# A change to a kernel

A Trainium2 kernel in raw Bass for eight cores. Each change is traced through the code before it is run; then its result is given, and at the end why.

## The inputs

From the reference program:

~~~python
kernel_name = 'mk_prb_d1_jaxref_r4_2d4126'
~~~

The reference program's inputs, by name, type and shape, before any split over the cores:

~~~text
L0_attn_x: float32 [8, 512, 256]
L0_attn_W_q: float32 [256, 256]
L0_attn_b_q: float32 [256]
L0_attn_W_k: float32 [256, 256]
L0_attn_b_k: float32 [256]
L0_attn_W_v: float32 [256, 256]
L0_attn_b_v: float32 [256]
L0_attn_W_o: float32 [256, 256]
L0_attn_b_o: float32 [256]
L0_attn_rel_k_table: float32 [5, 16]
L0_attn_rel_v_table: float32 [5, 16]
L0_ffn_W_r: float32 [256, 256]
L0_ffn_W_k: float32 [256, 256]
L0_ffn_W_v: float32 [256, 256]
L0_ffn_mu_r: float32 [256]
L0_ffn_mu_k: float32 [256]
~~~

## The kernel

This version passes the check below. Parts that the changes do not touch are left out, as marked.

~~~python
from contextlib import ExitStack
import numpy as np
import concourse.bass as bass
from concourse import mybir
F32 = mybir.dt.float32
F16 = mybir.dt.float16
ALU = mybir.AluOpType
AX = mybir.AxisListType
ACT = mybir.ActivationFunctionType
CORES = 8
P = 128
SEQ, E = 512, 256
HEADS, HD = 16, 16
CH = E // P
TB = SEQ // P
GROUP = 4
NG = HEADS // GROUP
PAIRS = HEADS // 2
SCALE = 0.25
M_UNIT = 64.0
TWO_UNITS = float(np.full(2, M_UNIT, np.float16).view(np.float32)[0])
MASKED = -1e30
EPS = 1e-5
M_ROW = 3 * HD
APART = 64
KEY_AT = [768, 0, 512, 384]
HEAD_COLS = 1280
STACK_ROWS = 64
SETS = [(pair, 1) for pair in range(PAIRS)]
SET_OF = list(range(PAIRS))
EARLY_SETS = 2
SHIFT = 112
(B_Q, B_K, B_V, REL_0, REL_1, REL_2, MU_R, MU_K, REL_V0) = range(0, 18, 2)
COLS = 18
WARM_UP = 12
STEPS = 64
LAST = 112
FIRST_FILL = 24
FILLS = [[(0, 0)], [(3, 384), (1, 0)], [(2, 0)]]
FILL_AT = [0, 3, 6]
EXP_AT = [0, 1, 3, 4, 6]
PV_AT = {0: 0, 2: 1, 3: 3, 5: 2}
PV_ORDER = [0, 1, 3, 2]
PE_AT = {
    1: [("proj", 0, 1, 0)], 3: [("proj", 0, 1, 1)], 5: [("proj", 1, 1, 0)], 7: [("proj", 1, 1, 1)],
    9: [("pairs", 0, 0)], 10: [("pairs", 0, 1)], 11: [("pairs", 0, 2)], 12: [("pairs", 0, 3), ("v", 0)],
    13: [("v", 1)], 14: [("v", 2)], 16: [("v", 4)], 17: [("v", 5)], 18: [("v", 6)],
    15: [("v", 3), ("m", 0)], 19: [("v", 7)], 20: [("m", 1)],
    21: [("pairs", 1, 0)], 22: [("pairs", 1, 1)], 23: [("pairs", 1, 2)], 24: [("pairs", 1, 3)],
    26: [("m", 2)], 34: [("m", 3)], 42: [("m", 4)], 52: [("m", 5)], 58: [("m", 6)], 66: [("m", 7), ("gate", 0)],
    27: [("ffn_k", 0, 0)], 28: [("ffn_k", 0, 1)], 32: [("ffn_k", 1, 0)], 33: [("ffn_k", 1, 1)],
    49: [("heads", 0)], 67: [("heads", 1)], 81: [("heads", 2)],
    68: [("gate", 1), ("gate", 2)], 70: [("gate", 3)], 72: [("gate", 4)], 73: [("gate", 5)],
    74: [("gate", 6)], 75: [("gate", 7)],
    76: [("ffn_v", 0)], 78: [("ffn_v", 1)], 79: [("ffn_v", 2)], 80: [("ffn_v", 3)], 82: [("ffn_v", 4)],
    84: [("yT", 0)], 85: [("ffn_v", 5)],
    95: [("ffn_v", 6), ("ffn_v", 7), ("heads", 3)], 96: [("o", 0)], 97: [("yT", 1)], 98: [("o", 1)],
    99: [("o", 2)], 100: [("o", 3)],
}
ACT_AT = {
    4: [("take_k", 1)], 6: [("mask_pair", 2)], 8: [("take_q", 1), ("take_k_near", 1)],
    10: [("band", 0), ("mask_pair", 3)],
    16: [("m_row", 0), ("band_exp", 0), ("v", 0)],
    19: [("v", 1)], 21: [("m_row", 1), ("band_exp", 1)],
    25: [("band", 1)],
    27: [("m_row", 2)], 28: [("band_exp", 2)], 29: [("relu", 0)], 34: [("relu", 1)],
    35: [("m_row", 3)], 36: [("band_exp", 3)],
    43: [("m_row", 4)], 44: [("band_exp", 4)], 47: [("oT", 0)], 53: [("m_row", 5)], 54: [("band_exp", 5)],
    59: [("m_row", 6)], 60: [("band_exp", 6)], 63: [("oT", 1)], 67: [("m_row", 7)], 68: [("band_exp", 7)],
    76: [("tanh", 0)], 77: [("tanh", 1)], 80: [("oT", 2)],
    88: [("yT", 0)], 94: [("oT", 3)], 98: [("yT", 1)],
}
DVE_AT = {
    12: [("beside", 0, 0)], 13: [("beside", 0, 1), ("settle", 0)], 14: [("shift", 0)], 16: [("settle", 1)], 17: [("shift", 1)],
    24: [("settle", 2)], 25: [("shift", 2)], 27: [("beside", 1, 0)], 28: [("beside", 1, 1)],
    32: [("settle", 3)], 33: [("shift", 3)],
    30: [("square", 0)], 35: [("square", 1)],
    40: [("settle", 4)], 41: [("shift", 4)],
    48: [("settle", 5)], 49: [("shift", 5)],
    50: [("denom", 0)], 52: [("invert", 0)], 53: [("normalise", 0)],
    56: [("settle", 6)], 57: [("shift", 6)],
    64: [("settle", 7), ("shift", 7)],
    72: [("denom", 1)], 74: [("invert", 1)], 75: [("normalise", 1)],
    84: [("denom", 2)], 86: [("invert", 2)], 87: [("normalise", 2)], 88: [("ffn", 0)],
    99: [("denom", 3)], 100: [("invert", 3)], 101: [("normalise", 3)], 102: [("yT_end",)], 103: [("ffn", 1)],
    104: [("out", 0)], 105: [("out", 1)],
}
def mixer_block(nc, x, w_qk_in, w_rest_in, cols_in_dram, rows_in_dram, out):
    with ExitStack() as ctx:
        def sb(name, shape, dt=F32):
            return ctx.enter_context(nc.sbuf_tensor(name, shape, dt))
        def sem(name):
            return ctx.enter_context(nc.semaphore(name))
        x_nat = sb("x_nat", [P, TB, E])
        w_qk = sb("w_qk", [P, 2, CH, E])
        w_rest = sb("w_rest", [P, 5, CH, E])
        cols = sb("cols", [P, COLS])
        rows = sb("rows", [P, E + 3 * HD])
        w_v, w_o = w_rest[:, 0], w_rest[:, 4]
        b_o_all = rows[:, 0:E]
# ... lines 101 to 119 left out
        q_pair = sb("q_pair", [P, 4, SEQ], F16)
        q_stack = sb("q_stack", [P, PAIRS, SEQ], F16)
        k_stack = sb("k_stack", [P, PAIRS, SEQ], F16)
        split_q = [nc.dram_tensor(f"split_q{c}", (2 * P, SEQ), F16, kind="Internal").ap() for c in range(CH)]
        split_k = [nc.dram_tensor(f"split_k{c}", (2 * P, SEQ), F16, kind="Internal").ap() for c in range(CH)]
        band = [sb(f"band{c}", [P, TB, 2, 8]) for c in range(CH)]
        beside = [sb(f"beside{c}", [P, TB, 8]) for c in range(CH)]
        mx = [sb(f"mx{s}", [P, 2 * n, TB]) for s, (_, n) in enumerate(SETS)]
        m16 = [sb(f"m16_{s}", [P, 2 * n, TB], F16) for s, (_, n) in enumerate(SETS)]
        mT = [sb(f"mT{s}", [2 * n * TB, P], F16) for s, (_, n) in enumerate(SETS)]
        band_arg = sb("band_arg", [P, 2, HEADS, TB])
        band_exp = sb("band_exp", [P, 2, HEADS, TB])
        band_sum = [sb(f"band_sum{g}", [P, GROUP, TB]) for g in range(NG)]
        band_a, band_b = sb("band_a", [P, TB, GROUP, HD]), sb("band_b", [P, TB, GROUP, HD])
        band_v = [sb(f"band_v{g}", [P, TB, GROUP, HD]) for g in range(NG)]
        v0 = sb("v0", [P, TB, HEADS, 2 * HD])
        v_own, v_next, v_prev = (sb(n, [P, TB, E]) for n in ("v_own", "v_next", "v_prev"))
        oT = [sb(f"oT{g}", [P, SEQ]) for g in range(NG)]
        denom, inv = ([sb(f"{n}{g}", [P, TB, GROUP]) for g in range(NG)] for n in ("denom", "inv"))
        num = [sb(f"num{g}", [P, TB, GROUP, HD]) for g in range(NG)]
        y = xn
        yT = sb("yT", [P, CH, SEQ])
        dx, xr, xk = (sb(n, [P, CH, SEQ]) for n in ("dx", "xr", "xk"))
        ffn_act = sb("ffn_act", [P, CH, SEQ])
        gate = dx[:, :, :].rearrange("p c n -> p (c n)").rearrange("p (t n) -> p t n", n=E)
        w_sum = sb("w_sum", [P, TB, E])
        result = w_sum
        probs = [sb(f"probs{i}", [P, GROUP, HEAD_COLS]) for i in (1, 0)][::-1]
        qf, kf = sb("qf", [P, CH, SEQ]), sb("kf", [P, CH, SEQ])
        k_own, k_prev = sb("k_own", [P, CH, SEQ]), sb("k_prev", [P, CH, SEQ])
        band_prod = sb("band_prod", [P, CH, 2, SEQ])
        def psum(name, *shape):
            return ctx.enter_context(nc.psum_tensor(name, [P, *shape], F32))
        bank = [psum(f"bank{i}", SEQ) for i in range(3)]
        fill_banks = psum("fill_banks", 3, SEQ)
        bank += [fill_banks[:, i, :] for i in range(3)] + [psum(f"bank{i}", SEQ) for i in (6, 7)]
        max_bank, fill_bank, o_bank, turn = bank[0:3], bank[3:6], bank[6], bank[7]
        xn_bank = {(0, 0): bank[6], (1, 0): bank[7], (0, 1): bank[5], (1, 1): bank[1]}
        proj_bank = {(0, 0): bank[4], (1, 0): bank[5], (0, 1): bank[6], (1, 1): bank[7]}
        ffn_k_bank, gate_bank, ffn_v_bank, attn_bank, y_bank = (
            (o_bank, o_bank), (bank[0], bank[1]), (bank[2], bank[0]), (bank[1], bank[2]), (bank[3], turn))
        x_in = [sem(f"x_in{j}") for j in range(2)]
        w_in = [sem(f"w_{n}_in") for n in ("k", "q", "v", "ffn_o")]
        stack_ends, ones_ready = sem("stack_ends"), sem("ones_ready")
        cols_in, rows_in = sem("cols_in"), sem("rows_in")
        warm_ready, ident_ready, consts_ready, cols_ready, rows_ready = (
            sem(n) for n in ("warm_ready", "ident_ready", "consts_ready", "cols_ready", "rows_ready"))
        stats_made, aggr_made, roots_made, rstd_made, xn_made, xn_turned = (
            sem(n) for n in ("stats_made", "aggr_made", "roots_made", "rstd_made", "xn_made", "xn_turned"))
        xf_act, xf_dve = sem("xf_act"), sem("xf_dve")
        proj_made = [sem("k_made"), sem("q_made")]
        kh_made, kf_made, qf_made, qh_made, q_masked, q_masked_act = (
            sem(n) for n in ("kh_made", "kf_made", "qf_made", "qh_made", "q_masked", "q_masked_act"))
        k_near_made = sem("k_near_made")
        low_made, split_stored, stack_loaded = sem("low_made"), [], []
        for c in range(CH):
            split_stored.append([sem(f"stored_{n}{c}") for n in ("kh", "qh", "kl", "ql")])
            stack_loaded.append(sem(f"stack_loaded{c}"))
        prod_made, pairs_summed, band_taken, beside_made = (
            sem(n) for n in ("prod_made", "pairs_summed", "band_taken", "beside_made"))
        max_scored = [sem("first_max_scored"), sem("second_max_scored")]
        max_taken, m_rounded, m_turned, m_copied, band_shifted, band_exped = (
            sem(n) for n in ("max_taken", "m_rounded", "m_turned", "m_copied", "band_shifted",
                             "band_exped"))
        m_row = [sem(f"m_row{s}") for s in range(len(SETS))]
        v_made, v_taken, v_sides_made, v_shifted = (
            sem(n) for n in ("v_made", "v_taken", "v_sides_made", "v_shifted"))
        scored = [sem("first_scored"), sem("second_scored")]
        probs_made, probs_masked, o_added, o_taken = (
            sem(n) for n in ("probs_made", "probs_masked", "o_added", "o_taken"))
        band_step, band_values, heads_turned, heads_taken, denom_made, inv_made, y_made = (
            sem(n) for n in ("band_step", "band_values", "heads_turned", "heads_taken", "denom_made", "inv_made",
                             "y_made"))
        y_turned, yT_stored, yT_end_stored, attn_made, summed = (
            sem(n) for n in ("y_turned", "yT_stored", "yT_end_stored", "attn_made", "summed"))
        dx_made, xk_made, xr_made, ffn_k_made, relu_made, squared, gate_made, tanh_made = (
            sem(n) for n in ("dx_made", "xk_made", "xr_made", "ffn_k_made", "relu_made", "squared", "gate_made",
                             "tanh_made"))
        ffn_v_made, ffn_taken, residual_made, ffn_added = (
            sem(n) for n in ("ffn_v_made", "ffn_taken", "residual_made", "ffn_added"))
        out_stored = sem("out_stored")
        def heads_of(s):
            first, n = SETS[s]
            return 2 * first, 2 * (first + n)
        def in_chunk(s):
            lo, hi = heads_of(s)
            return lo // 8, slice(lo % 8, lo % 8 + hi - lo)
        block = ctx.enter_context(nc.Block())
        @block.sync
        def _(sp):
            x_rows = x.rearrange("(t p) e -> p t e", p=P)
            for j in range(2):
                sp.dma_start(x_nat[:, 2 * j:2 * j + 2, :], x_rows[:, 2 * j:2 * j + 2, :]).then_inc(x_in[j], 16)
            for n in (1, 0):
                sp.dma_start(w_qk[:, n], w_qk_in[:, n]).then_inc(w_in[n], 16)
            sp.dma_start(cols[:, :], cols_in_dram).then_inc(cols_in, 16)
            sp.dma_start(rows[:, :], rows_in_dram).then_inc(rows_in, 16)
            sp.wait_ge(x_in[0], 16)
            sp.wait_ge(x_in[1], 16)
            sp.dma_start(w_rest[:, 0:1], w_rest_in[:, 0:1]).then_inc(w_in[2], 16)
            sp.wait_ge(w_in[0], 16)
            sp.wait_ge(w_in[1], 16)
            sp.dma_start(w_rest[:, 1:5], w_rest_in[:, 1:5]).then_inc(w_in[3], 16)
            def store(c, n, src, dst, half, ready, value):
                sp.wait_ge(ready, value)
                sp.dma_start(dst[c][P * half:P * (half + 1), :], src[:, c, :]).then_inc(split_stored[c][n], 16)
            def load(c, stored, stack, src, slab, first, halves):
                for n in stored:
                    sp.wait_ge(split_stored[c][n], 16)
                rows = src[c].rearrange("(l b e i) t -> b l e (i t)", l=2, b=2, i=4)
                for b in range(2):
                    at = APART * b + HD * slab
                    sp.dma_start(stack[at:at + HD * halves, 4 * c:4 * c + 4, :].rearrange("p i t -> p (i t)"),
                                 rows[b, first:first + halves]).then_inc(stack_loaded[c], 16)
            def stores(c):
                store(c, 0, kh, split_k, 0, kh_made, c + 1)
                store(c, 1, qh, split_q, 0, qh_made, c + 1)
                store(c, 2, kl, split_k, 1, low_made, 2 * c + 1)
                store(c, 3, ql, split_q, 1, low_made, 2 * c + 2)
            def loads(c):
                load(c, (0,), k_stack, split_k, 0, 0, 1)
                load(c, (1,), q_stack, split_q, 2, 0, 1)
                load(c, (0, 2), k_stack, split_k, 1, 0, 2)
                load(c, (1, 3), q_stack, split_q, 0, 0, 2)
            def store_m(s):
                sp.wait_ge(m_copied, s + 1)
                sp.dma_start(q_stack[M_ROW::APART, s, :].rearrange("b (t q) -> b t q", q=P),
                             mT[s][:, :]).then_inc(m_row[s], 16)
            sp.wait_ge(stack_ends, 2)
            stores(0)
            loads(0)
            stores(1)
            loads(1)
            store_m(EARLY_SETS)
            sp.wait_ge(v_sides_made, 2)
            sp.wait_ge(consts_ready, 5)
            sp.dma_start(v_prev[1:SHIFT + 1, :, :], v_next[0:SHIFT, :, :]).then_inc(v_shifted, 16)
            sp.dma_start(v_prev[SHIFT + 1:P, :, :], v_next[SHIFT:P - 1, :, :]).then_inc(v_shifted, 16)
            sp.dma_start(v_prev[0:1, 1:TB, :], v_next[P - 1:P, 0:TB - 1, :]).then_inc(v_shifted, 16)
            for s in range(EARLY_SETS + 1, len(SETS)):
                store_m(s)
            out_rows = out.rearrange("(t p) e -> p t e", p=P)
            for j in range(2):
                sp.wait_ge(summed, j + 1)
                sp.dma_start(out_rows[:, 2 * j:2 * j + 2, :], result[:, 2 * j:2 * j + 2, :]).then_inc(out_stored, 16)
            sp.wait_ge(out_stored, 32)
        @block.gpsimd
        def _(pool):
# ... lines 268 to 300 left out
            def low_halves(c):
                for whole, high, low, made, high_made in ((kf, kh, kl, kf_made, kh_made), (qf, qh, ql, qf_made, qh_made)):
                    pool.wait_ge(made, c + 1)
                    pool.wait_ge(high_made, c + 1)
                    nc.gpsimd.tensor_tensor(low[:, c, :], whole[:, c, :], high[:, c, :], ALU.subtract).then_inc(low_made, 1)
            def band_products(c):
                pool.wait_ge(k_near_made, 2 * c + 2)
                pool.wait_ge(qf_made, c + 1)
                nc.gpsimd.tensor_tensor(band_prod[:, c, 0, :], k_own[:, c, :], qf[:, c, :], ALU.mult)
                nc.gpsimd.tensor_tensor(band_prod[:, c, 1, 1:SEQ], k_prev[:, c, 0:SEQ - 1], qf[:, c, 1:SEQ],
                                        ALU.mult).then_inc(prod_made, 1)
            def value_sides(dst, rel):
                wide = [P, TB * HEADS, HD]
                nc.gpsimd.tensor_tensor(dst[:, :, :].rearrange("p t (h d) -> p (t h) d", d=HD),
                                        v0[:, :, :, 0:HD].rearrange("p t h d -> p (t h) d"),
                                        rel[:, :].unsqueeze(1).to_broadcast(wide), ALU.add).then_inc(v_sides_made, 2)
            def mask(pair, j, fills):
                pool.wait_ge(probs_made, fills)
                width = P if j == TB - 1 else P + 1
                part = probs[pair // 2 % 2][:, 2 * (pair % 2):2 * (pair % 2) + 2, KEY_AT[j]:KEY_AT[j] + width]
                nc.gpsimd.affine_select(out=part, in_=part, compare_op=ALU.is_ge, fill=0.0, base=-2,
                                        pattern=[[0, 2], [1, width]], channel_multiplier=-1).then_inc(probs_masked, 1)
            def mask_pair(pair):
                for j, fills in ((0, 2), (1, 4), (3, 4), (2, 5)):
                    mask(pair, j, 5 * pair + fills)
# ... lines 326 to 345 left out
            def residual(j):
                w = slice(2 * j, 2 * j + 2)
                nc.gpsimd.tensor_tensor(w_sum[:, w, :], x_nat[:, w, :], b_o_all.unsqueeze(1).to_broadcast([P, 2, E]),
                                        ALU.add).then_inc(residual_made, 1)
            def add_ffn(j):
                w = slice(2 * j, 2 * j + 2)
                pool.wait_ge(ffn_taken, j + 1)
                pool.wait_ge(residual_made, j + 1)
                nc.gpsimd.tensor_tensor(w_sum[:, w, :], w_sum[:, w, :], gate[:, w, :], ALU.add).then_inc(ffn_added, 1)
            residual(0)
            residual(1)
# ... lines 357 to 378 left out
        def _(act):
# ... lines 380 to 386 left out
            for j in range(2):
                act.wait_ge(xn_turned, j + 1)
                at = 1 + 2 * P * j
                nc.scalar.activation(xf[:, 0, at:at + 2 * P], xn_bank[0, j][:, 0:2 * P], ACT.Copy).then_inc(xf_act, 1)
            def take_k(c):
                act.wait_ge(proj_made[0], c + 1)
                act.wait_ge(cols_ready, 6)
                for dst, made in ((kh, kh_made), (kf, kf_made)):
                    nc.scalar.activation(dst[:, c, :], proj_bank[0, c][:, :], ACT.Identity,
                                         bias=k_bias[:, c:c + 1]).then_inc(made, 1)
            def take_k_near(c):
                for dst, bias in ((k_own, k_own_bias), (k_prev, k_prev_bias)):
                    nc.scalar.activation(dst[:, c, :], proj_bank[0, c][:, :], ACT.Identity,
                                         bias=bias[:, c:c + 1]).then_inc(k_near_made, 1)
            def take_q(c):
                act.wait_ge(proj_made[1], c + 1)
                act.wait_ge(cols_in, 16)
                for dst, made in ((qh, qh_made), (qf, qf_made)):
                    nc.scalar.activation(dst[:, c, :], proj_bank[1, c][:, :], ACT.Identity,
                                         bias=cols[:, B_Q + c:B_Q + c + 1]).then_inc(made, 1)
            def take_band(c):
                act.wait_ge(pairs_summed, c + 1)
                nc.scalar.activation(band[c][:, :, :, :].rearrange("p t a h -> p (t a h)"), turn[:, 0:2 * 8 * TB],
                                     ACT.Copy).then_inc(band_taken, 1)
            def mask_pair(i):
                nc.scalar.activation(q_pair[:, i, :], qh[:, 0, :], ACT.Copy, scale=pair_ones[:, i:i + 1]).then_inc(q_masked_act, 1)
            def take_v(j):
                act.wait_ge(v_made, j + 1)
                nc.scalar.activation(v0[:, 2 * j:2 * j + 2, :, 0:HD], fill_bank[j][:, :].rearrange("p (t h d) -> p t h d", t=2, d=HD),
                                     ACT.Copy).then_inc(v_taken, 1)
            def take_m(s):
                lo, hi = heads_of(s)
                act.wait_ge(m_turned, s + 1)
                nc.scalar.activation(mT[s][:, :], turn[0:(hi - lo) * TB, 0:P // 2].bitcast(F16), ACT.Copy).then_inc(m_copied, 1)
                if s < EARLY_SETS:
                    act.wait_ge(m_copied, s + 1)
                    nc.scalar.dma_start(q_stack[M_ROW::APART, s, :].rearrange("b (t q) -> b t q", q=P),
                                        mT[s][:, :]).then_inc(m_row[s], 16)
            def exp_band(s):
                lo, hi = heads_of(s)
                act.wait_ge(band_shifted, s + 1)
                nc.scalar.activation(band_exp[:, :, lo:hi, :], band_arg[:, :, lo:hi, :], ACT.Exp,
                                     scale=SCALE).then_inc(band_exped, 1)
            def take_oT(g):
                act.wait_ge(o_added, g + 1)
                nc.scalar.activation(oT[g][:, :], o_bank[:, :], ACT.Copy).then_inc(o_taken, 1)
            def take_yT(c):
                act.wait_ge(y_turned, 2 + c)
                tokens = slice(0, SEQ // (1 + c))
                nc.scalar.activation(yT[:, c, tokens], y_bank[1 - c][:, tokens], ACT.Identity, bias=v_bias[:, c:c + 1]).then_inc(yT_stored, 1)
            def relu(c):
                act.wait_ge(ffn_k_made, c + 1)
                nc.scalar.activation(ffn_act[:, c, :], ffn_k_bank[c][:, :], ACT.Relu, scale=0.5).then_inc(relu_made, 1)
            def tanh(j):
                act.wait_ge(gate_made, j + 1)
                nc.scalar.activation(gate[:, 2 * j:2 * j + 2, :].rearrange("p t n -> p (t n)"), gate_bank[j][:, :],
                                     ACT.Tanh, scale=0.5).then_inc(tanh_made, 1)
            def exp_fill(pair, f):
                g, first = pair // 2, 2 * (pair % 2)
                if f == 0 and pair % 2 == 0 and g >= 2:
                    act.wait_ge(o_added, g - 1)
                if f == 4:
                    act.wait_ge(scored[0], 3 * pair + 3)
                    act.wait_ge(scored[1], 3 * pair + 3)
                    dst = probs[g % 2][:, first:first + 2, KEY_AT[2]:KEY_AT[2] + 2 * P]
                    src = fill_banks[:, 1:3, 0:2 * P]
                else:
                    b, j = f % 2, f // 2
                    act.wait_ge(scored[b], 3 * pair + 1 + j)
                    dst, src = probs[g % 2][:, first + b, KEY_AT[j]:KEY_AT[j] + SEQ], fill_bank[f % 3][:, :]
                nc.scalar.activation(dst, src, ACT.Exp, scale=SCALE).then_inc(probs_made, 1)
            jobs = dict(take_k=take_k, take_k_near=take_k_near, take_q=take_q, band=take_band, mask_pair=mask_pair, v=take_v, m_row=take_m,
                        band_exp=exp_band, oT=take_oT, yT=take_yT, relu=relu, tanh=tanh)
            take_q(0)
            take_k(0)
            take_k_near(0)
            act.wait_ge(ones_ready, 2)
            act.wait_ge(qh_made, 1)
            mask_pair(1)
            for n in range(LAST):
                for job, *args in ACT_AT.get(n, ()):
                    jobs[job](*args)
                pair, at = (n - FIRST_FILL) // 8, (n - FIRST_FILL) % 8
                if 0 <= pair < PAIRS and at in EXP_AT:
                    exp_fill(pair, EXP_AT.index(at))
        @block.vector
        def _(dve):
            dve.wait_ge(ident_ready, 2)
            by_channel = ident[:, :].rearrange("p (b d i) -> p i b d", b=2, i=4)
            nc.vector.tensor_reduce(head_ones[:, :].rearrange("p (i b) -> p i b", b=2), by_channel, AX.X, ALU.add).then_inc(ones_ready, 1)
            nc.vector.tensor_reduce(pair_ones[:, :], by_channel, AX.XY, ALU.add).then_inc(ones_ready, 1)
            for j in range(2):
                dve.wait_ge(x_in[j], 16)
                for t in (2 * j, 2 * j + 1):
                    last = nc.vector.bn_stats(stats[:, t, :], x_nat[:, t, :])
                last.then_inc(stats_made, 1)
                dve.wait_ge(stats_made, j + 1)
                for t in (2 * j, 2 * j + 1):
                    last = nc.vector.bn_aggr(mean_var[:, t, :], stats[:, t, :])
                last.then_inc(aggr_made, 1)
# ... lines 487 to 494 left out
            for j in range(2):
                dve.wait_ge(xn_turned, j + 1)
                at = 1 + 2 * P * j
                nc.vector.tensor_copy(xf[:, 1, at:at + 2 * P], xn_bank[1, j][:, 0:2 * P]).then_inc(xf_dve, 1)
            def mix(c, dst, rest, made):
                dve.wait_ge(dx_made, c + 1)
                nc.vector.scalar_tensor_tensor(dst[:, c, :], dx[:, c, :], rest[:, c:c + 1], xf[:, c, 1:SEQ + 1], ALU.mult,
                                               ALU.add).then_inc(made, 1)
# ... lines 503 to 514 left out
            def near_max(c, step):
                if step == 0:
                    dve.wait_ge(band_taken, c + 1)
                    made = nc.vector.tensor_tensor(beside[c][:, :, :], band[c][:, :, 0, :], band[c][:, :, 1, :], ALU.max)
                else:
                    dve.wait_ge(beside_made, 2 * c + 1)
                    made = nc.vector.tensor_scalar(beside[c][:, :, :], beside[c][:, :, :], -1.0 / M_UNIT, None, ALU.mult)
                made.then_inc(beside_made, 1)
            def settle(s):
                c, eight = in_chunk(s)
                first, n = SETS[s]
                dve.wait_ge(max_taken, 8 * (first + n))
                dve.wait_ge(beside_made, 2 * c + 2)
                nc.vector.scalar_tensor_tensor(m16[s][:, :, :], mx[s][:, :, :], -1.0 / M_UNIT,
                                               beside[c][:, :, eight].rearrange("p t h -> p h t"),
                                               ALU.mult, ALU.min).then_inc(m_rounded, 1)
            def shift_band(s):
                c, eight = in_chunk(s)
                lo, hi = heads_of(s)
                dve.wait_ge(m_rounded, s + 1)
                for a in range(2):
                    last = nc.vector.scalar_tensor_tensor(band_arg[:, a, lo:hi, :], m16[s][:, :, :], M_UNIT,
                                                          band[c][:, :, a, eight].rearrange("p t h -> p h t"),
                                                          ALU.mult, ALU.add)
                last.then_inc(band_shifted, 1)
            def take_heads(g):
                src = turn[:, :].rearrange("p (t h d) -> p t h d", t=TB, h=GROUP)
                dve.wait_ge(heads_turned, g + 1)
                dve.wait_ge(band_values, g + 1)
                nc.vector.tensor_tensor(denom[g][:, :, :], src[:, :, :, HD], band_sum[g][:, :, :].rearrange("p h t -> p t h"),
                                        ALU.add).then_inc(denom_made, 1)
                nc.vector.tensor_tensor(num[g][:, :, :, :], src[:, :, :, 0:HD], band_v[g][:, :, :, :],
                                        ALU.add).then_inc(heads_taken, 1)
            def invert(g):
                dve.wait_ge(denom_made, g + 1)
                nc.vector.reciprocal(inv[g][:, :, :], denom[g][:, :, :]).then_inc(inv_made, 1)
            def normalise(g):
                dve.wait_ge(inv_made, g + 1)
                dve.wait_ge(heads_taken, g + 1)
                nc.vector.tensor_tensor(y[:, :, GROUP * g * HD:GROUP * (g + 1) * HD].rearrange("p t (h d) -> p t h d", d=HD),
                                        num[g][:, :, :, :], inv[g][:, :, :].unsqueeze(3).to_broadcast([P, TB, GROUP, HD]),
                                        ALU.mult).then_inc(y_made, 1)
            def take_yT_end():
                dve.wait_ge(y_turned, 4)
                tokens = slice(SEQ // 2, SEQ)
                nc.vector.tensor_scalar(yT[:, 1, tokens], turn[:, tokens], v_bias[:, 1:2], None, ALU.add).then_inc(yT_end_stored, 1)
            def square(c):
                dve.wait_ge(relu_made, c + 1)
                nc.vector.scalar_tensor_tensor(ffn_act[:, c, :], ffn_k_bank[c][:, :], 0.0, ffn_act[:, c, :], ALU.max,
                                               ALU.mult).then_inc(squared, 1)
            def take_ffn(j):
                dve.wait_ge(ffn_v_made, j + 1)
                dve.wait_ge(tanh_made, j + 1)
                half = gate[:, 2 * j:2 * j + 2, :].rearrange("p t n -> p (t n)")
                nc.vector.scalar_tensor_tensor(half, half, 1.0, ffn_v_bank[j][:, :], ALU.add, ALU.mult).then_inc(ffn_taken, 1)
            def take_out(j):
                dve.wait_ge(attn_made, j + 1)
                dve.wait_ge(ffn_added, j + 1)
                w = slice(2 * j, 2 * j + 2)
                nc.vector.tensor_tensor(result[:, w, :].rearrange("p t n -> p (t n)"), attn_bank[j][:, :],
                                        w_sum[:, w, :].rearrange("p t n -> p (t n)"), ALU.add).then_inc(summed, 1)
            jobs = dict(beside=near_max, settle=settle, shift=shift_band, denom=take_heads, invert=invert,
                        normalise=normalise, yT_end=take_yT_end, square=square, ffn=take_ffn, out=take_out)
            for n in range(LAST):
                if n < STEPS:
# ... lines 580 to 583 left out
                    nc.vector.tensor_tensor_reduce(out=max_bank[n % 3][:, 0:width], in0=max_bank[n % 3][:, 0:width],
                                                   in1=key_mask[:, SEQ - width:SEQ], scale=1.0, scalar=MASKED,
                                                   op0=ALU.add, op1=ALU.max,
                                                   accum_out=mx[s][:, 2 * (pair - SETS[s][0]) + b, qb:qb + 1]).then_inc(max_taken, 1)
                for job, *args in DVE_AT.get(n, ()):
                    jobs[job](*args)
        @block.tensor
        def _(pe):
# ... lines 592 to 603 left out
            pe.wait_ge(xf_dve, 2)
            def project(n, c, ci):
                if ci == 0 and c == 0:
                    pe.wait_ge(w_in[n], 16)
                last = nc.tensor.matmul(proj_bank[n, c][:, :], w_qk[:, n, ci, P * c:P * (c + 1)], xf[:, ci, 1:SEQ + 1],
                                        start=(ci == 0), stop=(ci == CH - 1))
                if ci == CH - 1:
                    last.then_inc(proj_made[n], 1)
            def values(i):
                t, ci = i // CH, i % CH
                if i == 0:
                    pe.wait_ge(w_in[2], 16)
                    pe.wait_ge(k_near_made, 2)
                    pe.wait_ge(qf_made, 1)
                last = nc.tensor.matmul(fill_bank[t // 2][:, E * (t % 2):E * (t % 2 + 1)], xf[:, ci, 1 + P * t:1 + P * (t + 1)],
                                        w_v[:, ci, :], start=(ci == 0), stop=(ci == CH - 1))
                if i % 4 == 3:
                    last.then_inc(v_made, 1)
            def sum_pairs(c, t):
                if t == 0:
                    pe.wait_ge(prod_made, c + 1)
                    pe.wait_ge(consts_ready, 3)
                    pe.wait_ge(ones_ready, 2)
                    pe.wait_ge(*TURN_FREE["pairs", c])
                for a in range(2):
                    at = 8 * (2 * t + a)
                    last = nc.tensor.matmul(turn[:, at:at + 8], band_prod[:, c, a, P * t:P * (t + 1)], head_ones[:, 0:8],
                                            start=True, stop=True)
                if t == TB - 1:
                    last.then_inc(pairs_summed, 1)
            TURN_FREE = {
                ("m", 0): (band_taken, 1), ("m", 1): (m_copied, 1), ("m", 2): (band_taken, 2), ("m", 3): (m_copied, 3),
                ("m", 4): (m_copied, 4), ("m", 5): (heads_taken, 1), ("m", 6): (m_copied, 6), ("m", 7): (m_copied, 7),
                ("pairs", 0): (qf_made, 2), ("pairs", 1): (m_copied, 2), ("heads", 0): (m_copied, 5), ("heads", 1): (m_copied, 8),
                ("heads", 2): (heads_taken, 2), ("y", 0): (heads_taken, 3), ("heads", 3): (yT_stored, 1), ("y", 1): (heads_taken, 4),
            }
            def turn_m(s):
                n = SETS[s][1]
                pe.wait_ge(m_rounded, s + 1)
                pe.wait_ge(*TURN_FREE["m", s])
                if s == 0:
                    pe.wait_ge(ident_ready, 3)
                nc.tensor.transpose(turn[0:2 * n * TB, 0:P // 2].bitcast(F16), m16[s][:, :, :].rearrange("p h t -> p (h t)"),
                                    ident16[:, :]).then_inc(m_turned, 1)
            def turn_heads(g):
                pe.wait_ge(o_taken, g + 1)
                pe.wait_ge(*TURN_FREE["heads", g])
                for t in range(TB):
                    last = nc.tensor.transpose(turn[:, P * t:P * (t + 1)], oT[g][:, P * t:P * (t + 1)], ident[:, :])
                last.then_inc(heads_turned, 1)
            def turn_y(c):
                pe.wait_ge(y_made, 2 * c + 2)
                for j in range(2):
                    if c == 1 and j == 0:
                        pe.wait_ge(probs_made, 5 * PAIRS - 1)
                    else:
                        pe.wait_ge(*TURN_FREE["y", c])
                    for t in (2 * j, 2 * j + 1):
                        last = nc.tensor.transpose((y_bank[0] if c == 1 and j == 0 else turn)[:, P * t:P * (t + 1)],
                                                   y[:, t, P * c:P * (c + 1)], ident[:, :])
                    last.then_inc(y_turned, 1)
            def ffn_keys(c, ci):
                if ci == 0:
                    pe.wait_ge(*((k_near_made, 4) if c == 0 else (squared, 1)))
                    pe.wait_ge(xk_made, CH)
                    pe.wait_ge(w_in[3], 16)
                last = nc.tensor.matmul(ffn_k_bank[c][:, :], w_rest[:, 1, ci, P * c:P * (c + 1)], xk[:, ci, :],
                                        start=(ci == 0), stop=(ci == CH - 1))
                if ci == CH - 1:
                    last.then_inc(ffn_k_made, 1)
            def gates(i):
                t, ci = i // CH, i % CH
                if i == 0:
                    pe.wait_ge(xr_made, CH)
                    pe.wait_ge(max_taken, STEPS)
                last = nc.tensor.matmul(gate_bank[t // 2][:, E * (t % 2):E * (t % 2 + 1)],
                                        xr[:, ci, P * t:P * (t + 1)], w_rest[:, 2, ci, :], start=(ci == 0), stop=(ci == CH - 1))
                if i % 4 == 3:
                    last.then_inc(gate_made, 1)
            def ffn_values(i):
                t, ci = i // CH, i % CH
                if i == 0:
                    pe.wait_ge(squared, 2)
                if i == 4:
                    pe.wait_ge(tanh_made, 1)
                last = nc.tensor.matmul(ffn_v_bank[t // 2][:, E * (t % 2):E * (t % 2 + 1)],
                                        ffn_act[:, ci, P * t:P * (t + 1)], w_rest[:, 3, ci, :], start=(ci == 0), stop=(ci == CH - 1))
                if i % 4 == 3:
                    last.then_inc(ffn_v_made, 1)
            def project_out(i):
                ci, j = i // 2, i % 2
                if ci == 0:
                    pe.wait_ge(*((tanh_made, 2) if j == 0 else (ffn_taken, 1)))
                if j == 0:
                    pe.wait_ge(yT_stored, ci + 1)
                elif ci == 1:
                    pe.wait_ge(yT_end_stored, 1)
                for t in (2 * j, 2 * j + 1):
                    last = nc.tensor.matmul(attn_bank[j][:, E * (t % 2):E * (t % 2 + 1)], yT[:, ci, P * t:P * (t + 1)],
                                            w_o[:, ci, :], start=(ci == 0 and t % 2 == 0), stop=(ci == CH - 1),
                                            skip_group_check=True)
                if ci == CH - 1:
                    last.then_inc(attn_made, 1)
            def max_scores(n):
                pair, qb = n // 8, TB - 1 - n % 8 // 2
                qs, ks = slice(P * qb, P * (qb + 1)), slice(0, P * (qb + 1))
                if n == 0:
                    pe.wait_ge(kh_made, 1)
                if n == STEPS // 2:
                    pe.wait_ge(stack_loaded[1], 16 * 8)
                if n < STEPS // 2 and n % 8 == 0:
                    pe.wait_ge(*((q_masked, 1) if pair == 0 else (q_masked_act, pair)))
                for b in range(2):
                    if n + b >= 3:
                        pe.wait_ge(max_taken, n + b - 2)
                    if pair < 4:
                        rows = slice(APART * b, APART * (b + 1))
                        query, keys = q_pair[rows, pair, qs], kh[rows, 0, ks]
                    else:
                        rows = slice(APART * b, APART * b + M_ROW)
                        query, keys = q_stack[rows, pair, qs], k_stack[rows, pair, ks]
                    nc.tensor.matmul(max_bank[(n + b) % 3][:, ks], query, keys, start=True, stop=True).then_inc(max_scored[b], 1)
            def fill(pair, f):
                if f == 0:
                    pe.wait_ge(stack_loaded[pair // 4], 16 * 8)
                    pe.wait_ge(m_row[pair], 16)
                    if pair == 0:
                        pe.wait_ge(v_taken, 2)
                if pair > 0 or f > 0:
                    pe.wait_ge(probs_made, 5 * pair + f if f == 0 else 5 * pair + f + 1)
                for j, col in FILLS[f]:
                    for b in range(2):
                        rows = slice(APART * b, APART * b + STACK_ROWS)
                        last = nc.tensor.matmul(fill_bank[(2 * f + b) % 3][:, col:col + SEQ - P * j],
                                                k_stack[rows, pair, P * j:P * (j + 1)], q_stack[rows, pair, P * j:SEQ],
                                                start=True, stop=True)
                        if (j, col) == FILLS[f][-1]:
                            last.then_inc(scored[b], 1)
            def weigh_values(g, j):
                pe.wait_ge(probs_masked, 8 * g + 5 + PV_ORDER.index(j))
                if j == PV_ORDER[0]:
                    if g == 0:
                        pe.wait_ge(squared, 2)
                        pe.wait_ge(consts_ready, 4)
                    else:
                        pe.wait_ge(o_taken, g)
                for i in range(GROUP):
                    last = nc.tensor.matmul(o_bank[32 * i:32 * (i + 1), P * j:SEQ], v0[:, j, GROUP * g + i, :],
                                            probs[g % 2][:, i, KEY_AT[j]:KEY_AT[j] + SEQ - P * j], start=(j == PV_ORDER[0]),
                                            stop=(j == PV_ORDER[-1]), skip_group_check=True)
                if j == PV_ORDER[-1]:
                    last.then_inc(o_added, 1)
            jobs = dict(proj=project, v=values, pairs=sum_pairs, m=turn_m, heads=turn_heads, yT=turn_y,
                        ffn_k=ffn_keys, gate=gates, ffn_v=ffn_values, o=project_out)
            for n, c, ci in ((1, 0, 0), (1, 0, 1), (0, 0, 0), (0, 0, 1)):
                project(n, c, ci)
            for n in range(LAST):
                if n < STEPS and n % 2 == 0:
                    max_scores(n)
                pair, at = (n - FIRST_FILL) // 8, (n - FIRST_FILL) % 8
                if 0 <= pair < PAIRS and at in FILL_AT:
                    fill(pair, FILL_AT.index(at))
                g, at = (n - FIRST_FILL) // 16 - 1, (n - FIRST_FILL) % 16
                if 0 <= g < NG and at in PV_AT:
                    weigh_values(g, PV_AT[at])
                for job, *args in PE_AT.get(n, ()):
                    jobs[job](*args)
def kernel(L0_attn_x, L0_attn_W_q, L0_attn_b_q, L0_attn_W_k, L0_attn_b_k, L0_attn_W_v, L0_attn_b_v, L0_attn_W_o,
           L0_attn_b_o, L0_attn_rel_k_table, L0_attn_rel_v_table, L0_ffn_W_r, L0_ffn_W_k, L0_ffn_W_v, L0_ffn_mu_r,
           L0_ffn_mu_k):
    import concourse.bacc as bacc
    from concourse.bass_utils import run_bass_kernel_spmd
    def by_channel(w):
        return np.asarray(w).reshape(CH, P, E).transpose(1, 0, 2)
    def column(v):
        return np.asarray(v).reshape(CH, P).T
    apart = np.arange(E).reshape(CH, PAIRS // CH, 2, HD).transpose(0, 2, 3, 1).reshape(-1)
    w_qk = np.stack([by_channel(np.asarray(L0_attn_W_k)[:, apart]), by_channel(np.asarray(L0_attn_W_q)[:, apart])], axis=1)
    w_rest = np.stack([by_channel(L0_attn_W_v), by_channel(np.asarray(L0_ffn_W_k).T), by_channel(np.asarray(L0_ffn_W_r).T),
                       by_channel(np.asarray(L0_ffn_W_v).T), by_channel(L0_attn_W_o)], axis=1)
    rel_k = [np.tile(np.asarray(L0_attn_rel_k_table)[r], HEADS)[apart] for r in range(3)]
    cols = np.concatenate([column(v) for v in (np.asarray(L0_attn_b_q)[apart], np.asarray(L0_attn_b_k)[apart], L0_attn_b_v, *rel_k, L0_ffn_mu_r, L0_ffn_mu_k,
                                              np.tile(np.asarray(L0_attn_rel_v_table)[0], HEADS))], axis=1)
    row = np.concatenate([np.asarray(L0_attn_b_o), np.asarray(L0_attn_rel_v_table)[0:3].reshape(-1)])
    rows = np.broadcast_to(row, (P, row.size))
    shared = {n: np.ascontiguousarray(a) for n, a in (("w_qk_dram", w_qk), ("w_rest_dram", w_rest), ("cols_dram", cols), ("rows_dram", rows))}
    x = np.asarray(L0_attn_x)
    nc = bacc.Bacc("TRN2", target_bir_lowering=False, num_devices=CORES, dynamic_dma_scratch_size=4096)
    args = [nc.dram_tensor("x_dram", (SEQ, E), F32, kind="ExternalInput").ap()]
    args += [nc.dram_tensor(n, a.shape, F32, kind="ExternalInput").ap() for n, a in shared.items()]
    args.append(nc.dram_tensor("out_dram", (SEQ, E), F32, kind="ExternalOutput").ap())
    mixer_block(nc, *args)
    run = run_bass_kernel_spmd(nc, [{"x_dram": np.ascontiguousarray(x[b]), **shared} for b in range(CORES)],
                               core_ids=list(range(CORES)))
    return np.stack([run.results[b]["out_dram"] for b in range(CORES)])
~~~

## The check

Each version is built for the chip and then run in the instruction-level simulator with its race detector on. The run must end, and the outputs must be finite and agree with the reference within bounds. A version can fail by a data race, a semaphore race, a deadlock, NaN or inf, wrong values, a read of memory that it has not written, or a refusal by the build. The simulator fills memory that was never written with NaN and refuses most reads of bytes that still belong to an earlier tile. The race detector takes semaphore waits and drains, with what follows from them, as order. Queue order serves between TensorE's matmuls and transposes, except in the row-tile case below; on another engine it does not order a compute instruction's write after an earlier compute instruction's read, whatever the distance. It also counts as data races, when nothing orders them, two engines on one PSUM bank and 32-partition quadrant, reads included; two matmuls from different row tiles of one tiling mode into one bank and quadrant; and two Pool instructions in which different Q7 cores both read or both write the same 16 partitions, the cores being counted from each operand's start partition. A wait on an engine's compute instruction covers its earlier compute instructions. Most reads of SBUF or PSUM bytes last written under another tensor's name are refused, padding included.

## Change 1, to the kernel above

~~~diff
--- before.py
+++ after.py
@@ -35,54 +35,51 @@
 WARM_UP = 12
 STEPS = 64
 LAST = 112
-FIRST_FILL = 24
+FILL_FIRST = [24, 31, 38, 45, 52, 58, 64, 70]
+PV_FIRST = [40, 54, 66, 78]
 FILLS = [[(0, 0)], [(3, 384), (1, 0)], [(2, 0)]]
 FILL_AT = [0, 3, 6]
 EXP_AT = [0, 1, 3, 4, 6]
-PV_AT = {0: 0, 2: 1, 3: 3, 5: 2}
+PV_AT = [0, 2, 3, 5]
 PV_ORDER = [0, 1, 3, 2]
 PE_AT = {
     1: [("proj", 0, 1, 0)], 3: [("proj", 0, 1, 1)], 5: [("proj", 1, 1, 0)], 7: [("proj", 1, 1, 1)],
     9: [("pairs", 0, 0)], 10: [("pairs", 0, 1)], 11: [("pairs", 0, 2)], 12: [("pairs", 0, 3), ("v", 0)],
-    13: [("v", 1)], 14: [("v", 2)], 16: [("v", 4)], 17: [("v", 5)], 18: [("v", 6)],
-    15: [("v", 3), ("m", 0)], 19: [("v", 7)], 20: [("m", 1)],
-    21: [("pairs", 1, 0)], 22: [("pairs", 1, 1)], 23: [("pairs", 1, 2)], 24: [("pairs", 1, 3)],
-    26: [("m", 2)], 34: [("m", 3)], 42: [("m", 4)], 52: [("m", 5)], 58: [("m", 6)], 66: [("m", 7), ("gate", 0)],
-    27: [("ffn_k", 0, 0)], 28: [("ffn_k", 0, 1)], 32: [("ffn_k", 1, 0)], 33: [("ffn_k", 1, 1)],
-    49: [("heads", 0)], 67: [("heads", 1)], 81: [("heads", 2)],
-    68: [("gate", 1), ("gate", 2)], 70: [("gate", 3)], 72: [("gate", 4)], 73: [("gate", 5)],
-    74: [("gate", 6)], 75: [("gate", 7)],
-    76: [("ffn_v", 0)], 78: [("ffn_v", 1)], 79: [("ffn_v", 2)], 80: [("ffn_v", 3)], 82: [("ffn_v", 4)],
-    84: [("yT", 0)], 85: [("ffn_v", 5)],
-    95: [("ffn_v", 6), ("ffn_v", 7), ("heads", 3)], 96: [("o", 0)], 97: [("yT", 1)], 98: [("o", 1)],
-    99: [("o", 2)], 100: [("o", 3)],
+    13: [("v", 1)], 14: [("v", 2)], 15: [("v", 3), ("m", 0)], 16: [("v", 4)], 17: [("v", 5)], 18: [("v", 6)], 19: [("v", 7)],
+    20: [("m", 1), ("ffn_k", 0, 0)], 21: [("pairs", 1, 0)], 22: [("pairs", 1, 1)], 23: [("pairs", 1, 2)], 24: [("ffn_k", 0, 1)],
+    25: [("pairs", 1, 3)], 27: [("m", 2)], 28: [("ffn_k", 1, 0)], 29: [("ffn_k", 1, 1)],
+    32: [("gate", 0)], 33: [("gate", 1)], 34: [("gate", 2)], 35: [("gate", 3), ("m", 3)],
+    36: [("ffn_v", 0)], 37: [("ffn_v", 1)], 39: [("ffn_v", 2)], 40: [("gate", 4), ("ffn_v", 3)],
+    41: [("gate", 5)], 42: [("gate", 6)], 43: [("gate", 7), ("m", 4)],
+    51: [("m", 5)], 52: [("ffn_v", 4)], 53: [("ffn_v", 5)], 54: [("ffn_v", 6)], 55: [("ffn_v", 7)], 48: [("heads", 0)],
+    59: [("m", 6)], 60: [("heads", 1)], 66: [("m", 7)], 72: [("yT", 0)], 76: [("heads", 2)], 77: [("o", 0)], 79: [("o", 1)],
+    86: [("heads", 3)], 97: [("yT", 1)], 98: [("o", 2)], 99: [("o", 3)],
 }
 ACT_AT = {
     4: [("take_k", 1)], 6: [("mask_pair", 2)], 8: [("take_q", 1), ("take_k_near", 1)],
     10: [("band", 0), ("mask_pair", 3)],
     16: [("m_row", 0), ("band_exp", 0), ("v", 0)],
     19: [("v", 1)], 21: [("m_row", 1), ("band_exp", 1)],
-    25: [("band", 1)],
-    27: [("m_row", 2)], 28: [("band_exp", 2)], 29: [("relu", 0)], 34: [("relu", 1)],
-    35: [("m_row", 3)], 36: [("band_exp", 3)],
-    43: [("m_row", 4)], 44: [("band_exp", 4)], 47: [("oT", 0)], 53: [("m_row", 5)], 54: [("band_exp", 5)],
-    59: [("m_row", 6)], 60: [("band_exp", 6)], 63: [("oT", 1)], 67: [("m_row", 7)], 68: [("band_exp", 7)],
-    76: [("tanh", 0)], 77: [("tanh", 1)], 80: [("oT", 2)],
-    88: [("yT", 0)], 94: [("oT", 3)], 98: [("yT", 1)],
+    25: [("band", 1)], 26: [("relu", 0)],
+    27: [("m_row", 2)], 28: [("band_exp", 2)], 30: [("relu", 1)],
+    35: [("tanh", 0), ("m_row", 3)], 36: [("band_exp", 3)],
+    43: [("tanh", 1), ("m_row", 4)], 44: [("band_exp", 4)], 47: [("oT", 0)], 51: [("m_row", 5)], 54: [("band_exp", 5)],
+    59: [("m_row", 6)], 60: [("band_exp", 6)], 61: [("oT", 1)], 67: [("m_row", 7)], 68: [("band_exp", 7)],
+    73: [("yT", 0)], 74: [("oT", 2)],
+    85: [("oT", 3)], 98: [("yT", 1)],
 }
 DVE_AT = {
     12: [("beside", 0, 0)], 13: [("beside", 0, 1), ("settle", 0)], 14: [("shift", 0)], 16: [("settle", 1)], 17: [("shift", 1)],
-    24: [("settle", 2)], 25: [("shift", 2)], 27: [("beside", 1, 0)], 28: [("beside", 1, 1)],
-    32: [("settle", 3)], 33: [("shift", 3)],
-    30: [("square", 0)], 35: [("square", 1)],
-    40: [("settle", 4)], 41: [("shift", 4)],
+    24: [("settle", 2)], 25: [("shift", 2)], 27: [("beside", 1, 0), ("square", 0)], 28: [("beside", 1, 1)],
+    31: [("square", 1)], 32: [("settle", 3)], 33: [("shift", 3)],
+    40: [("settle", 4)], 41: [("shift", 4), ("ffn", 0)],
     48: [("settle", 5)], 49: [("shift", 5)],
     50: [("denom", 0)], 52: [("invert", 0)], 53: [("normalise", 0)],
-    56: [("settle", 6)], 57: [("shift", 6)],
+    56: [("settle", 6), ("ffn", 1)], 57: [("shift", 6)],
     64: [("settle", 7), ("shift", 7)],
-    72: [("denom", 1)], 74: [("invert", 1)], 75: [("normalise", 1)],
-    84: [("denom", 2)], 86: [("invert", 2)], 87: [("normalise", 2)], 88: [("ffn", 0)],
-    99: [("denom", 3)], 100: [("invert", 3)], 101: [("normalise", 3)], 102: [("yT_end",)], 103: [("ffn", 1)],
+    66: [("denom", 1)], 67: [("invert", 1)], 68: [("normalise", 1)],
+    84: [("denom", 2)], 86: [("invert", 2)], 87: [("normalise", 2)],
+    99: [("denom", 3)], 100: [("invert", 3)], 101: [("normalise", 3)], 102: [("yT_end",)],
     104: [("out", 0)], 105: [("out", 1)],
 }
 def mixer_block(nc, x, w_qk_in, w_rest_in, cols_in_dram, rows_in_dram, out):
@@ -157,7 +154,7 @@
         xn_bank = {(0, 0): bank[6], (1, 0): bank[7], (0, 1): bank[5], (1, 1): bank[1]}
         proj_bank = {(0, 0): bank[4], (1, 0): bank[5], (0, 1): bank[6], (1, 1): bank[7]}
         ffn_k_bank, gate_bank, ffn_v_bank, attn_bank, y_bank = (
-            (o_bank, o_bank), (bank[0], bank[1]), (bank[2], bank[0]), (bank[1], bank[2]), (bank[3], turn))
+            (o_bank, o_bank), (o_bank, o_bank), (turn, turn), (bank[1], bank[2]), (bank[3], turn))
         x_in = [sem(f"x_in{j}") for j in range(2)]
         w_in = [sem(f"w_{n}_in") for n in ("k", "q", "v", "ffn_o")]
         stack_ends, ones_ready = sem("stack_ends"), sem("ones_ready")
@@ -466,9 +463,9 @@
             for n in range(LAST):
                 for job, *args in ACT_AT.get(n, ()):
                     jobs[job](*args)
-                pair, at = (n - FIRST_FILL) // 8, (n - FIRST_FILL) % 8
-                if 0 <= pair < PAIRS and at in EXP_AT:
-                    exp_fill(pair, EXP_AT.index(at))
+                for pair in range(PAIRS):
+                    if n - FILL_FIRST[pair] in EXP_AT:
+                        exp_fill(pair, EXP_AT.index(n - FILL_FIRST[pair]))
         @block.vector
         def _(dve):
             dve.wait_ge(ident_ready, 2)
@@ -632,10 +629,11 @@
                 if t == TB - 1:
                     last.then_inc(pairs_summed, 1)
             TURN_FREE = {
-                ("m", 0): (band_taken, 1), ("m", 1): (m_copied, 1), ("m", 2): (band_taken, 2), ("m", 3): (m_copied, 3),
-                ("m", 4): (m_copied, 4), ("m", 5): (heads_taken, 1), ("m", 6): (m_copied, 6), ("m", 7): (m_copied, 7),
-                ("pairs", 0): (qf_made, 2), ("pairs", 1): (m_copied, 2), ("heads", 0): (m_copied, 5), ("heads", 1): (m_copied, 8),
-                ("heads", 2): (heads_taken, 2), ("y", 0): (heads_taken, 3), ("heads", 3): (yT_stored, 1), ("y", 1): (heads_taken, 4),
+                ("pairs", 0): (qf_made, 2), ("m", 0): (band_taken, 1), ("m", 1): (m_copied, 1), ("pairs", 1): (m_copied, 2),
+                ("m", 2): (band_taken, 2), ("m", 3): (m_copied, 3), ("ffn_v", 0): (m_copied, 4), ("m", 4): (ffn_taken, 1),
+                ("heads", 0): (m_copied, 5), ("m", 5): (heads_taken, 1), ("ffn_v", 1): (m_copied, 6), ("m", 6): (ffn_taken, 2),
+                ("heads", 1): (m_copied, 7), ("m", 7): (heads_taken, 2), ("y", 0): (m_copied, 8), ("heads", 2): (yT_stored, 1),
+                ("heads", 3): (heads_taken, 3), ("y", 1): (heads_taken, 4),
             }
             def turn_m(s):
                 n = SETS[s][1]
@@ -675,7 +673,9 @@
                 t, ci = i // CH, i % CH
                 if i == 0:
                     pe.wait_ge(xr_made, CH)
-                    pe.wait_ge(max_taken, STEPS)
+                    pe.wait_ge(squared, 2)
+                if i == 4:
+                    pe.wait_ge(tanh_made, 1)
                 last = nc.tensor.matmul(gate_bank[t // 2][:, E * (t % 2):E * (t % 2 + 1)],
                                         xr[:, ci, P * t:P * (t + 1)], w_rest[:, 2, ci, :], start=(ci == 0), stop=(ci == CH - 1))
                 if i % 4 == 3:
@@ -684,16 +684,16 @@
                 t, ci = i // CH, i % CH
                 if i == 0:
                     pe.wait_ge(squared, 2)
-                if i == 4:
-                    pe.wait_ge(tanh_made, 1)
+                if i % 4 == 0:
+                    pe.wait_ge(*TURN_FREE["ffn_v", i // 4])
                 last = nc.tensor.matmul(ffn_v_bank[t // 2][:, E * (t % 2):E * (t % 2 + 1)],
                                         ffn_act[:, ci, P * t:P * (t + 1)], w_rest[:, 3, ci, :], start=(ci == 0), stop=(ci == CH - 1))
                 if i % 4 == 3:
                     last.then_inc(ffn_v_made, 1)
             def project_out(i):
                 ci, j = i // 2, i % 2
-                if ci == 0:
-                    pe.wait_ge(*((tanh_made, 2) if j == 0 else (ffn_taken, 1)))
+                if ci == 0 and j == 0:
+                    pe.wait_ge(max_taken, STEPS)
                 if j == 0:
                     pe.wait_ge(yT_stored, ci + 1)
                 elif ci == 1:
@@ -743,7 +743,7 @@
                 pe.wait_ge(probs_masked, 8 * g + 5 + PV_ORDER.index(j))
                 if j == PV_ORDER[0]:
                     if g == 0:
-                        pe.wait_ge(squared, 2)
+                        pe.wait_ge(tanh_made, 2)
                         pe.wait_ge(consts_ready, 4)
                     else:
                         pe.wait_ge(o_taken, g)
@@ -760,12 +760,12 @@
             for n in range(LAST):
                 if n < STEPS and n % 2 == 0:
                     max_scores(n)
-                pair, at = (n - FIRST_FILL) // 8, (n - FIRST_FILL) % 8
-                if 0 <= pair < PAIRS and at in FILL_AT:
-                    fill(pair, FILL_AT.index(at))
-                g, at = (n - FIRST_FILL) // 16 - 1, (n - FIRST_FILL) % 16
-                if 0 <= g < NG and at in PV_AT:
-                    weigh_values(g, PV_AT[at])
+                for pair in range(PAIRS):
+                    if n - FILL_FIRST[pair] in FILL_AT:
+                        fill(pair, FILL_AT.index(n - FILL_FIRST[pair]))
+                for g in range(NG):
+                    if n - PV_FIRST[g] in PV_AT:
+                        weigh_values(g, PV_ORDER[PV_AT.index(n - PV_FIRST[g])])
                 for job, *args in PE_AT.get(n, ()):
                     jobs[job](*args)
 def kernel(L0_attn_x, L0_attn_W_q, L0_attn_b_q, L0_attn_W_k, L0_attn_b_k, L0_attn_W_v, L0_attn_b_v, L0_attn_W_o,
~~~

### Trace

1. The diff, hunk by hunk.
 - Constants: `FIRST_FILL` becomes `FILL_FIRST` (8 starts) and `PV_FIRST` (4 starts). `PV_AT` becomes a list of offsets.
 - `PE_AT`, `ACT_AT`, `DVE_AT`: ffn_k, gate and ffn_v move earlier; the heads and m turns shift.
 - Banks: `gate_bank` becomes `(o_bank, o_bank)` (bank 6) and `ffn_v_bank` becomes `(turn, turn)` (bank 7).
 - The ACT loop finds its fill step by `FILL_FIRST`.
 - `TURN_FREE` is rewritten for 18 uses of bank 7.
 - `gates`: waits become `squared` 2, and `tanh_made` 1 at i = 4.
 - `ffn_values`: waits on `TURN_FREE["ffn_v", ...]`.
 - `project_out`: waits on `max_taken` 64.
 - `weigh_values`: for g = 0 the wait changes from `squared` 2 to `tanh_made` 2.
 - The PE loop uses the new starts.

2. Fill indexing. With `FILL_AT = [0, 3, 6]`, pair 0 fills at 24, 27, 30 and pair 1 at 31, 34, 37. The last pair fills at 70, 73, 76. Its exps end at 76, below 112. Starts differ by 7 or 6. At a distance of 6, pair 4 (start 52) has f = 2 at 58, and pair 5 has f = 0 at 58. The loop over pairs ascends, so pair 4 goes first on PE and on ACT. The order 5·pair + f of `probs_made` is kept. No fault here.

3. Does ffn_k at 20 reach bank 6 too early? `proj_bank[0, 1]` is bank 6, read by `take_k(1)` and `take_k_near(1)`. `ffn_keys(0, 0)` waits `k_near_made` 4, incremented at ACT 8 after those reads. `relu(0)` at ACT 26 needs `ffn_k(0, 1)`, issued at PE 24. `square(0)` at DVE 27 waits `relu_made` 1. `ffn_k(1, 0)` at PE 28 waits `squared` 1. `relu(1)` at ACT 30 needs PE 29, and `square(1)` at DVE 31 follows. Each wait points to work that is earlier in its queue. The relu and square reads of bank 6 are ordered by `relu_made`. Closed.

4. Does the early DVE work block the maxima that PE needs? At DVE 27 the reduction of step 27 comes first, then `near_max(1, 0)`. That waits `band_taken` 2, from ACT 25, which needs `pairs(1, 3)` at PE 25. PE 28 wants `max_taken` 26 and 27, for steps 0..26, all done before that point. Closed.

5. Gates, first half. PE 32 issues `gates(0)`, which waits `squared` 2; this covers the last reads of bank 6. PE 33, 34, 35 issue gates 1, 2, 3. `if i % 4 == 3` raises `gate_made` to 1 at i = 3. ACT 35 runs `tanh(0)` with `act.wait_ge(gate_made, 1)`, so `tanh_made` becomes 1. `gate` lies over `dx`; PE's waits on `xk_made` and `xr_made` precede the tanh through `gate_made`. The calls that make xr are in omitted lines, so their place in the queue is not shown.

6. Bank 7 up to that point. m 3 at PE 35 waits `m_copied` 3 (ACT 27). ACT 35 copies m 3 after `tanh(0)`, whose gate 3 stands ahead of m 3 at PE 35. `ffn_v(0)` at PE 36 waits `m_copied` 4, which follows. ffn_v 1 and 2 are at 37 and 39. Nothing closes on itself yet.

7. PE at n = 40, the crossing point. The loop body runs in the order `max_scores(n)`, fills, `weigh_values`, then `PE_AT.get(n)`. `max_scores(40)` wants `max_taken` up to 39; DVE reaches step 38 through `settle(3)` and `shift(3)`, which need only earlier work. No pair has a fill offset at 40 (40 − 38 = 2; 40 − 31 = 9). For g = 0, `n - PV_FIRST[0]` is 40 − 40 = 0, which is in `PV_AT`, so `weigh_values(0, 0)` is issued. Only then come the jobs `("gate", 4), ("ffn_v", 3)`.

8. What does that `weigh_values(0, 0)` wait for? First `probs_masked` 5. Then `j == PV_ORDER[0]` and `g == 0`, so `pe.wait_ge(tanh_made, 2)`. Who raises `tanh_made` from 1 to 2? Only `tanh(j)` increments it, and the second call is `tanh(1)` at ACT 43. That waits `gate_made` 2. The increments of `gate_made` come only at i = 3 and i = 7, so the second rides on `gates(7)`, listed under PE 43.

9. Can gates 4..7 be issued ahead of the wait? `gates(4)` is in `PE_AT[40]`, after the `for g in range(NG)` loop of the same n, and 5, 6, 7 are at 41, 42, 43. All four stand behind the wait in PE's one instruction stream. The Trainium skill states for TensorE that MATMULs start and complete in program order and only LDWEIGHTS may be pulled ahead; such a pull raises no `gate_made`. So `tanh_made` stays at 1: PE waits on ACT, ACT's `tanh(1)` waits on PE's gate 7. The `probs_masked` 5 wait in front cannot help; if it were unmet, PE would stop earlier.

10. Could a different path release it? The old code had `squared` 2 at this place, raised by DVE and independent of later PE work. The new wait is right in meaning, since gate half 1 sits in bank 6 until its tanh has read it, but it is placed ahead of the matmuls whose result it awaits. `gate_made` has no other incrementer in the printed lines; the omitted PE stretch precedes `project`, and every `gates` call comes from `PE_AT`.

11. Remaining places, briefly. m 4 at 43 waits `ffn_taken` 1; `ffn(0)` at DVE 41 needs `ffn_v(3)` at PE 40, also behind the blocked wait. `o` 0 waits `max_taken` 64, covering reads of banks 1 and 2. In the sequence m5, ffn_v1, m6, heads1, m7, y0, heads2, heads3, y1, each `TURN_FREE` entry names the reader of the use before it. None of this is reached.

12. Weighing. Up to PE 40 the changed bank sharing is ordered by `k_near_made`, `squared` and `m_copied`, and no race is found there. The closed circle `tanh_made` 2 → `gate_made` 2 → gate 7 → PE behind `weigh_values(0, 0)` holds on every schedule, without timing. The forecast is that the run stops with PE waiting on `tanh_made` and the other engines held behind it.

Verdict before the run: it deadlocks (chance of passing: 2 in 100).

### Result

The version deadlocked.

~~~text
DeadlockException: Deadlock detected!
simulate(): machine quiescent with 17 timeline(s) still parked — deadlock:
  core 0 I-1007: parked on SemWait { wait: SyncWait { sync_type: semaphore, id: 192, ant_name: Some("tanh_made"), wait_mode: sem_ge_imm, wait_value: Some(2), wait_reg: None }, receive_overhead_ns: 12 }
  core 0 I-119: parked on SemWait { wait: SyncWait { sync_type: semaphore, id: 152, ant_name: Some("m_copied"), wait_mode: sem_ge_imm, wait_value: Some(5), wait_reg: None }, receive_overhead_ns: 0 }
  core 0 I-220: parked on SemWait { wait: SyncWait { sync_type: semaphore, id: 169, ant_name: Some("probs_made"), wait_mode: sem_ge_imm, wait_value: Some(14), wait_reg: None }, receive_overhead_ns: 35 }
  core 0 I-397: parked on SemWait { wait: SyncWait { sync_type: semaphore, id: 167, ant_name: Some("first_scored"), wait_mode: sem_ge_imm, wait_value: Some(8), wait_reg: None }, receive_overhead_ns: 8 }
[cut]
~~~

## Trying a fix

Steps 8 and 9 found it: `tanh_made` 2 is `weigh_values(0, 0)`'s wait. The `first_scored` 8 line adds that `exp_fill(2, 2)` at ACT 41 awaits PE 41, ahead of `tanh(1)`. Gates 4 to 7 must precede PE 40, and `tanh(1)` ACT 41. The message is cut.

~~~diff
--- before.py
+++ after.py
@@ -50,6 +50,6 @@
     25: [("pairs", 1, 3)], 27: [("m", 2)], 28: [("ffn_k", 1, 0)], 29: [("ffn_k", 1, 1)],
     32: [("gate", 0)], 33: [("gate", 1)], 34: [("gate", 2)], 35: [("gate", 3), ("m", 3)],
-    36: [("ffn_v", 0)], 37: [("ffn_v", 1)], 39: [("ffn_v", 2)], 40: [("gate", 4), ("ffn_v", 3)],
-    41: [("gate", 5)], 42: [("gate", 6)], 43: [("gate", 7), ("m", 4)],
+    36: [("gate", 4), ("ffn_v", 0)], 37: [("gate", 5), ("ffn_v", 1)], 38: [("gate", 6)],
+    39: [("gate", 7), ("ffn_v", 2)], 40: [("ffn_v", 3)], 43: [("m", 4)],
     51: [("m", 5)], 52: [("ffn_v", 4)], 53: [("ffn_v", 5)], 54: [("ffn_v", 6)], 55: [("ffn_v", 7)], 48: [("heads", 0)],
     59: [("m", 6)], 60: [("heads", 1)], 66: [("m", 7)], 72: [("yT", 0)], 76: [("heads", 2)], 77: [("o", 0)], 79: [("o", 1)],
@@ -64,5 +64,5 @@
     27: [("m_row", 2)], 28: [("band_exp", 2)], 30: [("relu", 1)],
     35: [("tanh", 0), ("m_row", 3)], 36: [("band_exp", 3)],
-    43: [("tanh", 1), ("m_row", 4)], 44: [("band_exp", 4)], 47: [("oT", 0)], 51: [("m_row", 5)], 54: [("band_exp", 5)],
+    40: [("tanh", 1)], 43: [("m_row", 4)], 44: [("band_exp", 4)], 47: [("oT", 0)], 51: [("m_row", 5)], 54: [("band_exp", 5)],
     59: [("m_row", 6)], 60: [("band_exp", 6)], 61: [("oT", 1)], 67: [("m_row", 7)], 68: [("band_exp", 7)],
     73: [("yT", 0)], 74: [("oT", 2)],
~~~

Gate 4 needs `tanh(0)` from ACT 35; gate 7 at PE 39 releases `tanh(1)` at ACT 40, whose earlier exps need fills only up to PE 38. Then `weigh_values(0, 0)` proceeds with bank 6 already read. The later `TURN_FREE` waits recount without a circle. The remaining risk is the left-out Pool order: `band_values` 2 is now needed by DVE 66, before `m` 7, and a fault there would have been hidden. Chance of passing: 85 in 100.

The patched version passed the check.

The run confirms the recount: the later `TURN_FREE` waits close no circle, and the forecast's risk over the left-out Pool order, a guess at unseen lines, did not come about. No chip run was made. The patch cures the fault, keeping `tanh_made` 2 and `PV_FIRST`; gates 4 to 7 lose their later places. "`tanh(1)` ACT 41" is too strict: jobs precede the exp, so entry 41 serves. A later `PV_FIRST[0]`, with its dependents moved, is another place.

## Why change 1 failed

An engine that waits in its stream for a count must not hold behind the wait the instruction that raises it, or one that this instruction needs. Here `tanh(1)` on ACT raises the count, and gate 7, which it needs, stood behind PE's wait. This comes from the code's program order and the Trainium skill's page on TensorE, by which only LDWEIGHTS is pulled forward. Before the change the wait was `squared` 2, free of later PE work, and the gates used banks 0 and 1. A chip would hang too.

The trace in hindsight. The forecast was right, by the real cause. Steps 7 to 9 decided it.

Step 9 is true of the code's waits, but "ACT's `tanh(1)` waits on PE's gate 7" does not describe the stop, since ACT parks at its third exp of pair 2, before it reaches `tanh(1)`. The circle still holds, since that exp's fill stands behind the same PE wait.

The result settles what steps 8 and 9 left open: `probs_masked` 5 was met, as PE parked on `tanh_made`. The first run did not test the later bank sharing of step 11, nor the left-out xr calls of step 5 against the whole schedule; the patched version ran to the end with both in place and passed.

To carry over. When a rescheduled kernel swaps a wait for a later milestone, find which instructions raise that milestone and what those wait for in turn, and check that none of these sits behind the wait in the same engine's stream, including the order of the loop body within one step. On the engine that raises it, check in the same way every wait that stands ahead of the raising instruction.
